# A change to a kernel

A Trainium2 kernel in raw Bass. Each change is traced through the code before it is run; then its result is given, and at the end why.

## The inputs

The reference program's inputs, by name, type and shape:

~~~text
x: float32 [64, 64, 128]
ctx_1024: float32 [64, 64, 128]
mask_Bx1x1xS2_bf1: bool [64, 1, 1, 64]
g_xattn: float32 [2]
g_ffn: float32 [2]
L0_xattn_Wq: float32 [128, 128]
L0_xattn_bq: float32 [128]
L0_xattn_Wqa: float32 [128, 16]
L0_xattn_bqa: float32 [16]
L0_xattn_Wk: float32 [128, 128]
L0_xattn_bk: float32 [128]
L0_xattn_Wka: float32 [128, 16]
L0_xattn_bka: float32 [16]
L0_xattn_Wv: float32 [128, 128]
L0_xattn_bv: float32 [128]
L0_xattn_Wt: float32 [128, 128]
L0_xattn_bt: float32 [128]
L0_xattn_Wp: float32 [128, 128]
L0_xattn_bp: float32 [128]
L0_ffn_W_router: float32 [128, 8]
L0_ffn_b_router: float32 [8]
L0_ffn_W1: float32 [8, 128, 512]
L0_ffn_b1: float32 [8, 512]
L0_ffn_W2: float32 [8, 512, 128]
L0_ffn_b2: float32 [8, 128]
L1_xattn_Wq: float32 [128, 128]
L1_xattn_Wk: float32 [128, 128]
L1_xattn_Wv: float32 [128, 128]
L1_xattn_Wo: float32 [128, 128]
L1_ffn_router_w: float32 [8, 128]
L1_ffn_w1: float32 [8, 128, 512]
L1_ffn_w2: float32 [8, 512, 128]
~~~

## The kernel

This version passes the check below. Parts that the changes do not touch are left out, as marked.

~~~python
from contextlib import ExitStack
import concourse.bass as bass
from concourse import mybir
ALU = mybir.AluOpType
ACT = mybir.ActivationFunctionType
F32 = mybir.dt.float32
F16 = mybir.dt.float16
U32 = mybir.dt.uint32
I32 = mybir.dt.int32
U8 = mybir.dt.uint8
AX = mybir.AxisListType.X
ds = bass.ds
P = 128
D = 128
SEQ = 64
NB = 64
NTOK = NB * SEQ
NT = NTOK // P
CT_TILES = 4
CHUNK = CT_TILES * P
NC = NTOK // CHUNK
NP = NC // 2
CB = CHUNK // SEQ
H, DH = 16, 8
HP = H // 2
HG = 4
E, FF, TOPK = 8, 512, 2
# ... lines 28 to 32 left out
TILES = (SLOTS // TILE + E, SLOTS // TILE)
# ... lines 34 to 43 left out
QK_SCALE = (float(DH) ** -0.5, 1.0)
MASKED = -60000.0
STORED = 32
# ... lines 47 to 49 left out
XS_LEAD = 8
# ... lines 51 to 54 left out
def build(nc, A, out):
    ctx = ExitStack()
    with ctx:
        def sb(name, shape, dt=F32):
            return ctx.enter_context(nc.sbuf_tensor(name, shape, dt))
        def sem(name):
            return ctx.enter_context(nc.semaphore(name))
# ... lines 62 to 65 left out
        mask_dram = nc.dram_tensor("mask_row", [NT, P], F16).ap()
        X = sb("X", [P, NT, D + E])
        XN = sb("XN", [P, NT, D])
        W = sb("W", [P, 11, D])
        wq, wqT, wk, wkT, wv, wtT, wp, wq1T, wk1T, wv1T, wo1T = (W[:, i, :] for i in range(11))
# ... lines 71 to 81 left out
        ident = sb("ident", [P, P])
# ... lines 83 to 99 left out
        rstd = sb("rstd", [P, NT])
        std = sb("std", [P, NT])
        lpart = sb("lpart", [P, CT_TILES, E])
        nwt = sb("nwt", [P, 2, 2 * CT_TILES])
# ... lines 104 to 118 left out
        zrow = sb("zrow", [P, ROW16], F16)
# ... lines 120 to 125 left out
        big1 = sb("big1", [P, 80, E])
# ... lines 127 to 140 left out
        mask16 = sb("mask16", [NT, P], F16)
# ... lines 142 to 147 left out
        def at(kb, shape, dt=F32):
            size = {F32: 4, U32: 4, F16: 2}[dt]
            n = 1
            for s in shape:
                n *= s
            a = int(kb * 256)
            assert a + n * size // 4 <= WORK // 4, (kb, shape)
            v = work[:, a:a + n * size // 4]
            if dt is not F32:
                v = v.bitcast(dt)
            names = "abcdef"[:len(shape)]
            if len(shape) > 1:
                v = v.rearrange(f"p ({' '.join(names)}) -> p {' '.join(names)}",
                                **{k: s for k, s in zip(names[1:], shape[1:])})
            return v
# ... lines 163 to 182 left out
        kb16 = at(84, [H])
# ... lines 184 to 186 left out
        smx = at(84.75, [H])
        ssum = at(84.85, [16])
        srec = at(84.95, [16])
# ... lines 190 to 196 stand in the diff
        yrow = at(18.5, [XS_LEAD, 2, D])
        yc = at(44, [4, CT_TILES, TOPK, D])
        fixs = at(104, [7, ROW16], F16)
        qmask = at(0, [2, HG, HG, CHUNK], F16)
        kmask = at(77.5, [2, HG, HG, CHUNK], F16)
# ... lines 202 to 211 stand in the diff
        v9 = at(68, [2, CT_TILES, H, 2, DH + 1])
        xnT1 = at(40, [2, CHUNK])
        q16 = [w[:, 2 * s * CHUNK:2 * (s + 1) * CHUNK].rearrange("p (h n) -> p h n", h=2)
               for w, s in ((w1l, 0), (w1l, 1), (w1h, 0), (w1h, 1), (w1h, 2), (w1h, 3), (w1l, 2), (w1l, 3))]
        k16 = at(28, [NC, 2, CHUNK], F16)
        pack_more = at(4, [2, CT_TILES, TOPK, ROW16], F16)
        w1raw1 = w2[:, 3 * HG * CHUNK // 2:3 * HG * CHUNK // 2 + 2 * FF].rearrange("p (u n) -> p u n", u=2)
        pexp = XN[:, NT // 2:NT, :].rearrange("p (u t) d -> p u (t d)", u=2)
        PS = ctx.enter_context(nc.psum_tensor("PS", [P, 8, 512], F32))
        PF = PS[:, :, :].rearrange("p b n -> p (b n)")
        def banks(b, n):
            return PF[:, b * 512:b * 512 + n]
        w_late = sem("w_late")
# ... lines 225 to 237 left out
        att_ps, x1_done = sem("att_ps"), sem("x1_done")
# ... lines 239 to 245 left out
        tails = sem("tails")
        zero, filled = sem("zero"), sem("filled")
# ... lines 248 to 253 left out
        ff = {k: [sem(f"f_{k}{u}") for u in range(n)] for k, n in
              (("xin", XS_LEAD), ("xT", 2), ("xT_sb", 2), ("up", 2), ("hid", 2), ("y", 2), ("yrow", 2), ("turn", 1),
               ("stored", XS_LEAD), ("biased", 1))}
        rounds = [TILES[l] // XS_LEAD for l in range(2)]
        before = [0, rounds[0]]
        y_sum = sem("y_sum")
        x_ff = [sem(f"x_ff{l}") for l in range(2)]
        xn3, x3t_ps, x3t_sb = sem("xn3"), sem("x3t_ps"), sem("x3t_sb")
        qk_ps, qk_hi, qk_lo = sem("qk_ps"), sem("qk_hi"), sem("qk_lo")
        qk_out = [sem(f"qk_out{u}") for u in range(2)]
        mask_rows, mask_T, mask_sb, mask_out = (sem(f"mask_{k}") for k in ("rows", "T", "sb", "out"))
        blank, xnT1_read = sem("blank"), sem("xnT1_read")
# ... lines 266 to 272 stand in the diff
        s_ps, s_max = sem("s_ps"), sem("s_max")
        n_ready, nT_ps, nT_sb = sem("n_ready"), sem("nT_ps"), sem("nT_sb")
# ... lines 275 to 277 left out
        stored = sem("stored")
        YC = (6, 4)
# ... lines 280 to 305 left out
        def pair(p):
            return slice(2 * p * CT_TILES, (2 * p + 2) * CT_TILES)
# ... lines 308 to 323 left out
        def slots(l, c):
            return tiles(c if l == 0 else c % 4)
# ... lines 326 to 342 left out
        q_out, Q_STORED = x_in, 3 * 16 + PART_STORES
        QK_LOADS = 3 + HG
# ... lines 345 to 351 stand in the diff
                .rearrange("p b (s n) -> p b s n", s=2)
        def by_bank(x):
# ... lines 354 to 357 left out
        GROUPS = (NP, NP + 1)
        ROUTE = {"norm": (12, 20, 28, 33, 36), "choose": (13, 21, 28, 34, 37), "normed": (14, 22, 29, 34, 37),
# ... lines 360 to 364 left out
        def max_stored(engine):
            for term in range(2):
                diag = nmax_dram[term].rearrange("j b n -> (j b) n")[0:HG * HG:HG + 1, :]
                engine.dma_start(diag.rearrange("j (m n) -> m j n", n=P), nmaxT[64 * term:64 * term + 64, :]).then_inc(n_out, 16)
# ... lines 369 to 372 left out
        WEIGHTED_PS, TURNED_PS, HEADS_PS = PS[:, 4, 0:HG * SEQ], PS[:, 4, 2 * P:3 * P], PS[:, 5, 0:H * (DH + 1)]
        @block.gpsimd
        def _(pool):
# ... lines 376 to 410 left out
            g.memset(zrow[:], 0.0).then_inc(zero, 1)
# ... lines 412 to 417 left out
            for e in range(2):
                g.dma_start(w1raw[:, e, :], A["w1_0"][e]).then_inc(w1_in[0][e], 16)
# ... lines 420 to 434 left out
            def experts(l):
                def step(i, q):
                    pool.wait_ge(ff["yrow"][q % 2], (i + before[l]) * (XS_LEAD // 2) + q // 2 + 1)
                    g.tensor_tensor(turn[:, q:q + 1], lane[0:1, :], lane[0:1, :], ALU.mult).then_inc(ff["turn"][0], 1)
                    for u in range(2):
                        g.indirect_dma_start(
                            ys[l], bass.IndirectOffsetOnAxis(xin[:, q, u, :].bitcast(U32)[:, D:D + 1], 0),
                            yrow[:, q, u, :], None).then_inc(ff["stored"][q], 16)
                expert_tiles(pool, l, step)
            pool.wait_ge(fold_in, 4)
            g.tensor_copy(X[:, :, D:DE], bc(crow_lg, 1, NT))
            for e in range(E):
# ... lines 447 to 451 left out
                g.dma_start(w1raw[:, e % 2, :], A["w1_0"][e]).then_inc(w1_in[0][e % 2], 16)
# ... lines 453 to 483 left out
        def load_rows(sp, l, i_tile, q):
            for u in range(2):
                r = sp.value_load(rows_i[0:1, ds(i_tile * 2 + u, 1)], min_val=0, max_val=XS_ROWS - P)
                sp.dma_start(xin[:, q, u, :].bitcast(U32), xs[l][ds(r, P), :]).then_inc(ff["xin"][q], 16)
# ... lines 488 to 493 left out
        def _(sp):
# ... lines 495 to 498 left out
            for c in range(NC):
                sp.dma_start(X[:, tiles(c), 0:D], x_rows[:, tiles(c), :]).then_inc(x_in[c], 16)
                sp.dma_start(ctx_tok[:, tiles(c), :], c_rows[:, tiles(c), :]).then_inc(x_in[c], 16)
                if c == 1:
                    sp.dma_start(W[:], A["W"].rearrange("w i o -> i w o")).then_inc(w_in, 16)
                    sp.dma_start(wa[:], A["wa"].rearrange("w i o -> i w o")).then_inc(w_in, 16)
                    sp.dma_start(wr[:], A["wr"].rearrange("w i o -> i w o")).then_inc(w_in, 16)
                    sp.dma_start(brb[:], A["br"].partition_broadcast(P)).then_inc(w_in, 16)
                    sp.dma_start(bcol[:], A["bcol"]).then_inc(w_in, 16)
                    sp.dma_start(bacol[:], A["bacol"]).then_inc(w_in, 16)
# ... lines 509 to 515 stand in the diff
            sp.wait_ge(zero, 1)
            sp.dma_start(nmax_dram.rearrange("t j b n -> (t j b n)").rearrange("(p m n) -> p m n", p=P, m=2),
                         bc(zrow[:, 0:D * 2], 1, 2)).then_inc(filled, 16)
            def keys_stored(c):
                sp.wait_ge(qk_lo, c + 1)
# ... lines 521 to 531 stand in the diff
                sp.wait_ge(*scattered(0, u))
            def experts(l):
                def step(i, q):
                    wait(sp, ff["stored"][q], (i + before[l]) * STORED)
                    load_rows(sp, l, i * XS_LEAD + q, q)
                for q in range(0 if l == 0 else HEAD, XS_LEAD):
                    step(0, q)
                with sp.Fori(1, rounds[l]) as i:
                    for q in range(XS_LEAD):
                        step(i, q)
                if l == 0:
                    for c in range(NC // 2, NC):
                        keys_stored(c)
                for q in range(XS_LEAD):
                    sp.wait_ge(ff["stored"][q], STORED * (before[l] + rounds[l]))
            def y_load(l, c):
                rows, s_, _ = y_slot(l, c)
                if c >= YC[l]:
# ... lines 550 to 556 stand in the diff
            sp.dma_start(q3[96:97, :, :, :].rearrange("p u r n -> p (u r n)").rearrange("p (m n) -> p m n", n=P),
# ... lines 558 to 565 stand in the diff
            def load_keys(c):
                u = c % 2
                sp.wait_ge(k_blank, u + 1)
                if c >= 2:
                    sp.wait_ge(s_ps, CT_TILES * (c - 1))
                if c >= 3:
                    sp.wait_ge(st_ps, CT_TILES * (c - 2))
                sp.dma_start(k3[0:QK_ROWS, c % 3, :, :], qk_dram[1][c]).then_inc(qk_in[u], 16)
                blocks(kmask, 1, c, qk_in[u])
                row = mask_dram[tiles(c), :].rearrange("s p -> (s p)").unsqueeze(0).unsqueeze(1)
                sp.dma_start(kmask[96:97, u, :, :, :].rearrange("o j r n -> o (j r) n"),
                             row.broadcast_to([1, H, CHUNK])).then_inc(qk_in[u], 16)
            def load_queries(c):
# ... lines 579 to 585 stand in the diff
            def load_max(c):
                sp.wait_ge(nT_sb, c + 1)
                sp.wait_ge(n_in, 16 * c)
                max_stored(sp)
                if c >= 2:
                    sp.wait_ge(st_ps, CT_TILES * (c - 1))
                sp.wait_ge(n_out, 32 * (c + 1))
                max_loaded(sp, c)
            def w1_load(e):
# ... lines 595 to 622 stand in the diff
                         A["w2_1"].rearrange("e (c p) d -> p e c d", p=P)).then_inc(w2_in, 16)
            sp.wait_ge(table, 2)
# ... lines 625 to 629 left out
            experts(1)
            for c in range(NC):
                y_load(1, c)
            sp.wait_ge(stored, 16 * NC)
        @block.tensor
        def _(pe):
            t = nc.tensor
            def mm(o, lhsT, rhs, start=True, stop=True):
                return t.matmul(o, lhsT, rhs, start=start, stop=stop, skip_group_check=True)
# ... lines 639 to 646 left out
            mm(PS[:, 5, D:D + 1], wa32[:, 0, :, :].rearrange("p j h -> p (j h)"), bcol[:, 0:1]).then_inc(fold_ps, 1)
            def q_logits(c):
# ... lines 649 to 651 left out
                mm(PS[j:j + 32, 6 + c // 4, :], wqqa, xnT[:, cols(c)]).then_inc(soft["logits"], 1)
# ... lines 653 to 676 left out
            def weights_transposed(r, a):
                pe.wait_ge(soft["weights"], 2 * r + a + 1)
                if (r, a) == (1, 1):
                    pe.wait_ge(x1_done, 3)
# ... lines 681 to 685 left out
            def pool_(r, a):
# ... lines 687 to 689 left out
                if (r, a) == (1, 1):
                    pe.wait_ge(x1_done, 4)
# ... lines 692 to 697 left out
                mm(PS[:, 4 + a, :], w, xp[:, a * 512:(a + 1) * 512]).then_inc(soft["projected"], 1)
# ... lines 699 to 744 left out
            def key_parts(c):
                pe.wait_ge(u_done, NC)
                if c >= 2:
                    pe.wait_ge(qk_lo, c - 1)
                mm(PS[:, BANK_K[c % 2], :], wk1T, ctT[:, cols(c)]).then_inc(qk_ps, 1)
# ... lines 750 to 773 left out
            def experts(l):
# ... lines 775 to 832 left out
                down(n - 1, XS_LEAD - 1, expert(TILES[l] - 1))
            experts(0)
            pe.wait_ge(mask_rows, 1)
            t.transpose(PS[:, 4, 0:NT], mask_f[:], ident[0:NT, 0:NT]).then_inc(mask_T, 1)
            def query_transposed(c):
# ... lines 838 to 863 stand in the diff
                    pe.wait_ge(qk_in[c % 2], 16 * QK_LOADS * (c // 2 + 1))
                if T >= 1:
                    pe.wait_ge(s_max, T)
                for b in range(2):
                    q_ = slice(s * P + b * SEQ, s * P + (b + 1) * SEQ)
                    for r in range(HG):
                        ins = mm(PF[b * SEQ:(b + 1) * SEQ, r * 256:(r + 1) * 256], q3[0:97, c % 2, r, q_],
                                 kmask[0:97, c % 2, :, r, q_])
                ins.then_inc(s_ps, 1)
            def scores_by_key(T):
                c, s = T // CT_TILES, T % CT_TILES
                if s == 0:
                    pe.wait_ge(qm_in[c % 2], 16 * HG * (c // 2 + 1))
# ... lines 877 to 885 left out
            def weigh(T):
                c, s = T // CT_TILES, T % CT_TILES
                pe.wait_ge(p_done, T + 1)
                if s == 0:
                    pe.wait_ge(v9_sb, c + 1)
# ... lines 891 to 911 left out
            def heads_transposed(T):
# ... lines 913 to 916 left out
                t.transpose(TURNED_PS, onorm, ident[:]).then_inc(oT_ps, 1)
            def project_heads(T):
                pe.wait_ge(oT_sb, T + 1)
                if T >= 1:
                    pe.wait_ge(x3_done, T)
# ... lines 922 to 936 stand in the diff
                    heads_by_query(g - 2)
                if 0 <= g - 3 < NT:
                    heads_transposed(g - 3)
                if 0 <= g - 4 < NT:
                    project_heads(g - 4)
# ... lines 942 to 952 stand in the diff
                    for s in range(CT_TILES):
                        T = k * CT_TILES + s
                        ins = mm(PS[:, 7, s * D:(s + 1) * D], ctT[:, T * P:(T + 1) * P], wv1T)
                    ins.then_inc(v9_ps, 1)
                for k in route_at("rank", g):
                    pe.wait_ge(v9_sb, min(2 * k + 5, NC))
                    route_rank(1, k)
            route_total(1)
            experts(1)
        @block.scalar
        def _(act):
# ... lines 964 to 966 left out
            def load(c):
                act.wait_ge(xt_ps, c + 1)
                a.activation(xnT[:, cols(c)], PS[:, XT_BANK[c], :], ACT.Copy).then_inc(xt_done, 1)
                act.wait_ge(c_ps, c + 1)
                a.activation(ctT[:, cols(c)], PS[:, CT_BANK[c], :], ACT.Copy).then_inc(c_done, 1)
            def fold_copied():
                act.wait_ge(fold_ps, 2)
                a.activation(foldT.rearrange("p i d -> p (i d)"), PS[:, 4, :], ACT.Copy).then_inc(gates, 1)
            def route_high(l, c):
# ... lines 976 to 978 left out
                a.activation(pack_of(l, c)[:, :, 0, 0:D], XN[:, slots(l, c), :], ACT.Copy).then_inc(pack_hi, 1)
            def route_copy(l, c):
                act.wait_ge(pack_lo, l * NC + c + 1)
                a.activation(pack_of(l, c)[:, :, 1, 0:2 * D], pack_of(l, c)[:, :, 0, 0:2 * D], ACT.Copy).then_inc(rt[l]["packed"], 1)
            def route_exp(l, p):
                act.wait_ge(gap, l * NP + p + 1)
                a.activation(wexp[:, group(l, p)], wdif[:, group(l, p)], ACT.Exp).then_inc(gap_exp, 1)
            for step, m, n in ORDER:
# ... lines 987 to 989 left out
                elif step == "exp":
                    act.wait_ge(soft["shifted"], 2 * m + n + 1)
                    a.activation(se[:, half], sl[:, half], ACT.Exp, scale=float(DH) ** -0.5).then_inc(soft["exp"], 1)
                elif step == "pooled":
                    act.wait_ge(soft["pooled"], 2 * m + n + 1)
                    a.activation(xp[:, half], PS[:, 2 + n, :], ACT.Copy).then_inc(soft["pooled_sb"], 1)
                elif step == "keys":
                    act.wait_ge(gsem["ps"], m + 1)
                    act.wait_ge(consts, 2)
                    a.activation(g32[:, m * NB // 2:(m + 1) * NB // 2, 0:H], PS[:, 2 + m, :].rearrange("p (b h) -> p b h", h=H),
                                 ACT.Copy).then_inc(gsem["sb"], 1)
                elif step == "fold" and m == 0:
                    fold_copied()
                elif step == "keyparts":
                    for c in (2 * m, 2 * m + 1):
                        act.wait_ge(qk_ps, c + 1)
                        act.wait_ge(soft["head_prod"], 4)
                        a.activation(k16[:, c, 0, :], PS[:, BANK_K[c % 2], :], ACT.Copy).then_inc(qk_hi, 1)
# ... lines 1008 to 1014 left out
            def experts(l):
                f, i0 = ff, before[l]
                act.wait_ge(table, l + 1)
                act.wait_ge(w_late, 16 * NL)
                def step(i, q):
                    v, m = q % 2, (i + i0) * (XS_LEAD // 2) + q // 2
                    act.wait_ge(f["up"][v], m + 1)
                    wait(act, f["y"][v], m)
                    b = 2 + 2 * v
                    if l == 0:
                        e = act.value_load(eidx_i[0:1, l, ds(i * XS_LEAD + q, 1)], min_val=0, max_val=E - 1)
                        for c in range(FC):
                            ins = a.activation(hid[:, v, c, :], PF[:, b * 512 + c * TILE:b * 512 + (c + 1) * TILE],
                                               ACT.Relu, bias=b1[:, ds(e * FC + c, 1)], scale=1 / WSCALE)
                    else:
                        ins = a.activation(hid[:, v, :, :].rearrange("p c n -> p (c n)"), banks(b, 1024),
                                           ACT.Gelu, scale=1 / WSCALE)
                    ins.then_inc(f["hid"][v], 1)
                expert_tiles(act, l, step)
            experts(0)
            act.wait_ge(mask_T, 1)
            a.activation(mask_bias[:], PS[:, 4, 0:NT], ACT.Copy).then_inc(mask_sb, 1)
            act.wait_ge(ff["stored"][XS_LEAD - 1], STORED * rounds[0])
            def blanked(m, s_):
                a.activation(m.rearrange("p j r n -> p (j r n)").rearrange("p (m n) -> p m n", n=2 * D),
# ... lines 1040 to 1057 stand in the diff
                if 0 <= T < NT:
                    act.wait_ge(st_ps, T + 1)
# ... lines 1060 to 1068 stand in the diff
                T = g - 3
                if 0 <= T < NT:
# ... lines 1071 to 1073 left out
                    a.activation(oT[:, T % 2, :], TURNED_PS, ACT.Copy).then_inc(oT_sb, 1)
                k = chunk_at(g, 3 - LEAD)
                if k is not None:
                    act.wait_ge(nT_ps, k + 1)
                    if k >= 1:
                        act.wait_ge(n_out, 32 * k)
                    a.activation(nmaxT, PS[:, 7, 0:P // 2].bitcast(F16), ACT.Copy).then_inc(nT_sb, 1)
                    if k == 0:
# ... lines 1082 to 1087 stand in the diff
                    act.wait_ge(blank, 1)
                    if k >= 2:
                        act.wait_ge(av_ps, CT_TILES * (k - 1))
                    for hb in range(2):
                        ph = slice(hb * 64, hb * 64 + 64)
                        ins = a.activation(v9[ph, k % 2, :, :, hb, 0:DH].rearrange("p s h d -> p (s h) d"),
                                           PS[ph, 7, :].rearrange("p (n d) -> p n d", d=DH), ACT.Copy)
                    ins.then_inc(v9_sb, 1)
                    if k == 0:
                        act.wait_ge(q_blank, 1)
# ... lines 1098 to 1106 left out
            for c in range(NC):
                act.wait_ge(x_ff[1], c + 1)
                act.dma_start(out_rows[:, tiles(c), :], X[:, tiles(c), 0:D]).then_inc(stored, 16)
        @block.vector
        def _(dve):
            n = [0]
            v_ = nc.vector
            def link(ins):
                n[0] += 1
                ins.then_inc(dve_step, 1)
# ... lines 1117 to 1127 stand in the diff
                x, y, z = nwt[:, 0, 0:w], rstd[:, t], nwt[:, 1, 0:w]
                link(v_.tensor_scalar(x, mv[:, t, 1], EPS, None, ALU.add))
                link(v_.tensor_scalar(y.bitcast(I32), x.bitcast(I32), -0.5, float(0x5F3759DF), ALU.mult, ALU.add))
                link(v_.scalar_tensor_tensor(out=z, in0=y, scalar=-0.5 * RS_SCALE, in1=y, op0=ALU.mult, op1=ALU.mult))
                link(tt(z, z, x, ALU.mult))
                link(v_.scalar_tensor_tensor(out=y, in0=z, scalar=1.5 * RS_SCALE, in1=y, op0=ALU.add, op1=ALU.mult))
                link(tt(z, y, y, ALU.mult))
# ... lines 1135 to 1140 stand in the diff
                    ins = v_.tensor_scalar(XN[:, slot + s, :], X[:, T, 0:D], mv[:, T, 0:1], rstd[:, T:T + 1],
                                           ALU.subtract, ALU.mult)
                    if s % CT_TILES == CT_TILES - 1:
# ... lines 1144 to 1150 stand in the diff
                o = slice(e * FF, (e + 1) * FF)
                link(v_.tensor_scalar(w1h[:, o], raw[:, e % 2, :], WSCALE, None, ALU.mult))
                v_.scalar_tensor_tensor(out=w1l[:, o], in0=raw[:, e % 2, :], scalar=WSCALE, in1=w1h[:, o],
                                        op0=ALU.mult, op1=ALU.subtract).then_inc(w1_lo[l], 1)
            def load(c):
# ... lines 1156 to 1160 left out
                if c == 0:
                    dve.wait_ge(w_in, 16 * NW)
                    dve.wait_ge(consts, 1)
                    v_.tensor_copy(wa32[:, :, :, 0:H], bc(wa[:], 2, 4)).then_inc(fold_in, 1)
# ... lines 1165 to 1185 left out
            def shift(r, a):
# ... lines 1187 to 1198 left out
                tt(g3, g3, bc(mx, 2, SEQ), ALU.subtract).then_inc(soft["shifted"], 1)
            def weights(r, a):
# ... lines 1201 to 1205 left out
                tt(e3, e3, bc(srec[:, g_], 2, SEQ), ALU.mult).then_inc(soft["weights"], 1)
# ... lines 1207 to 1215 left out
            def heads(r, a):
# ... lines 1217 to 1224 left out
                if r == 0:
                    tt(gp[:, b_, :], bc(wa[:, 1, :], 1, NB // 2), bc(pq[:, b_], 2, H), ALU.mult).then_inc(gsem["moving"], 1)
# ... lines 1227 to 1273 left out
            def route_rows(l, p):
                t = group(l, p)
                a_, b2 = rtmp[:, 0, 0:width(t), :], rtmp[:, 1:3, 0:width(t), :]
# ... lines 1277 to 1347 left out
            for step, m, a in ORDER:
# ... lines 1349 to 1368 left out
                elif step == "keyparts":
                    for c in (2 * m, 2 * m + 1):
                        dve.wait_ge(qk_hi, c + 1)
                        tt(k16[:, c, 1, :], PS[:, BANK_K[c % 2], :], k16[:, c, 0, :], ALU.subtract)\
                            .then_inc(qk_lo, 1)
# ... lines 1374 to 1377 left out
                elif step == "rows":
# ... lines 1379 to 1382 left out
                elif step == "scale":
                    scaled_values(m)
                elif step == "add":
# ... lines 1386 to 1392 stand in the diff
                f, i0 = ff, before[l]
                def parts(i, q):
                    v, m = q % 2, (i + i0) * (XS_LEAD // 2) + q // 2
                    dve.wait_ge(f["xT"][v], m + 1)
                    wait(dve, f["up"][v], m)
                    v_.tensor_copy(xgT[:, v, :, :].rearrange("p h n -> p (h n)"), PS[:, v, 0:TILE].bitcast(F16))\
                        .then_inc(f["xT_sb"][v], 1)
                def result(i, q):
                    v, m = q % 2, (i + i0) * (XS_LEAD // 2) + q // 2
                    dve.wait_ge(f["y"][v], m + 1)
                    if not (isinstance(i, int) and i + i0 == 0):
                        dve.wait_ge(f["turn"][0], (i + i0 - 1) * XS_LEAD + q + 1)
                        dve.wait_ge(f["stored"][q], (i + i0) * STORED)
                    y = PS[:, 6 + v, 0:2 * D].rearrange("p (u d) -> p u d", u=2)
                    if l == 0:
                        e = dve.value_load(eidx_i[0:1, l, ds(i * XS_LEAD + q, 1)], min_val=0, max_val=E - 1)
                        tt(yrow[:, q, :, :], y, bc(b2b[:, ds(e * D, D)], 1, 2), ALU.add).then_inc(f["biased"][0], 1)
                        dve.wait_ge(f["biased"][0], i * XS_LEAD + q + 1)
                        y = yrow[:, q, :, :]
                    for u in range(2):
                        w = xin[:, q, u, :].bitcast(F32)[:, D + 1:D + 2]
                        ins = v_.tensor_scalar(yrow[:, q, u, :], y[:, u, :], w, None, ALU.mult)
                    ins.then_inc(f["yrow"][v], 1)
                def round_(i, first, last):
                    for q in range(XS_LEAD):
                        if q < XS_LEAD - 1:
                            parts(i, q + 1)
                        elif not last:
                            parts(i + 1, 0)
                        if q >= 1:
                            result(i, q - 1)
                        elif not first:
                            result(i - 1, XS_LEAD - 1)
                rounds_ = TILES[l] // XS_LEAD
                parts(0, 0)
                round_(0, True, False)
                with dve.Fori(1, rounds_ - 1) as i:
                    round_(i, False, False)
                round_(rounds_ - 1, False, True)
                result(rounds_ - 1, XS_LEAD - 1)
            def combine(l, c):
                rows, s_, value = y_slot(l, c)
                x = X[:, tiles(c), 0:D]
                if l == 0:
                    dve.wait_ge(y_sum, c + 1)
                else:
                    dve.wait_ge(s_, value)
# ... lines 1440 to 1449 stand in the diff
            link(v_.tensor_scalar(mask_f[:], mask_f[:], -1.0, None, ALU.add))
            v_.tensor_scalar(mask_f[:], mask_f[:], BIG, None, ALU.mult).then_inc(mask_rows, 1)
            v_.tensor_scalar(wox[:], wox[:], gt[:, 1:2], None, ALU.mult)
            link(v_.memset(cum16[:], 0.0))
            link(v_.memset(v9, 0.0))
# ... lines 1455 to 1473 stand in the diff
                if 0 <= T < NT:
                    dve.wait_ge(o_ps, T + 1)
                    tt(X[:, T, :], X[:, T, :], PS[:, 6, 0:DE], ALU.add).then_inc(x3_done, 1)
                T = g - 3
                if 0 <= T < NT:
# ... lines 1479 to 1481 left out
                    if T >= 1:
                        dve.wait_ge(oT_ps, T)
# ... lines 1484 to 1502 stand in the diff
                    route_lg(1, k)
                for k in route_at("choose", g):
# ... lines 1505 to 1508 left out
                    route_rows(1, k)
                    route_weights(1, k)
# ... lines 1511 to 1518 stand in the diff
            route_table(1)
            experts(1)
            for c in range(NC):
                combine(1, c)
_OUT = ((NB, SEQ, D), "float32")
def kernel(**inputs):
# ... lines 1525 to 1553 left out
    A, feed = {}, {}
    for name, a in arrays.items():
        a = np.ascontiguousarray(a)
        feed[f"in_{name}"] = a
        A[name] = nc.dram_tensor(f"in_{name}", a.shape, mybir.dt.from_np(a.dtype), kind="ExternalInput").ap()
# ... lines 1559 to 1562 left out
~~~

## The check

Each version is built for the chip and then run in the instruction-level simulator with its race detector on. The run must end, and the outputs must be finite and agree with the reference within bounds. A version can fail by a data race, a semaphore race, a deadlock, NaN or inf, wrong values, a read of memory that it has not written, or a refusal by the build. The simulator fills memory that was never written with NaN and refuses most reads of bytes that still belong to an earlier tile. The race detector takes semaphore waits and drains, with what follows from them, as order. Queue order serves between TensorE's matmuls and transposes, except in the row-tile case below; on another engine it does not order a compute instruction's write after an earlier compute instruction's read, whatever the distance. It also counts as data races, when nothing orders them, two engines on one PSUM bank and 32-partition quadrant, reads included; two matmuls from different row tiles of one tiling mode into one bank and quadrant; and two Pool instructions in which different Q7 cores both read or both write the same 16 partitions, the cores being counted from each operand's start partition. A wait on an engine's compute instruction covers its earlier compute instructions. Most reads of SBUF or PSUM bytes last written under another tensor's name are refused, padding included.

## Change 1, to the kernel above

~~~diff
--- before.py
+++ after.py
@@ -190,7 +190,7 @@
         uT = at(85.5, [2, CHUNK])
         w1raw = at(90, [2, FF])
         padt = at(94, [E, 2, ROW16], F16)
-        b2b = at(104, [E * D])
+        b2b = at(44, [E * D])
         xin = at(0, [XS_LEAD, 2, ROW16], F16)
         xgT = at(8.25, [2, 2, TILE], F16)
         hid = at(10.25, [2, FC, TILE])
@@ -202,10 +202,11 @@
         oTs = at(44, [2, 4 * SEQ])
         q3 = at(32, [2, HG, CHUNK], F16)
         k3 = w2[:, 0:3 * HG * CHUNK // 2].bitcast(F16).rearrange("p (u r n) -> p u r n", u=3, r=HG)
-        rmaxq = at(48, [2, CT_TILES, H])
-        nmax = at(48.5, [CT_TILES * H])
-        nmax16 = at(48.75, [2, CT_TILES * H], F16)
-        nmaxT = at(49, [P], F16)
+        maxf = big1[:].rearrange("p a e -> p (a e)")
+        rmaxq = maxf[:, 0:128].rearrange("p (u s h) -> p u s h", u=2, s=CT_TILES)
+        nmax = maxf[:, 128:192]
+        nmax16 = maxf[:, 192:256].bitcast(F16).rearrange("p (u n) -> p u n", u=2)
+        nmaxT = maxf[:, 256:320].bitcast(F16)
         orec = at(49.25, [H])
         onorm = at(49.5, [H * DH])
         oT = at(50.5, [2, P])
@@ -266,7 +267,7 @@
         ones_in = sem("ones_in")
         qk_in = [sem(f"qk_in{u}") for u in range(2)]
         qm_in = [sem(f"qm_in{u}") for u in range(2)]
-        q_blank, k_blank = sem("q_blank"), sem("k_blank")
+        q_blank, q_blank1, k_blank = sem("q_blank"), sem("q_blank1"), sem("k_blank")
         n_out = sem("n_out")
         n_in = sem("n_in")
         v9_ps, v9_sb = sem("v9_ps"), sem("v9_sb")
@@ -345,7 +346,8 @@
         LEAD = 6
         G0, G1 = -LEAD - 2, NT + 10
         BANK_RANK = (6, 7)
-        BANK_Q, BANK_K, BANK_X3, BANK_LG = (2, 5), (4, 5), (3, 4), 6
+        BANK_K, BANK_LG = (4, 5), 6
+        BANK_X3, BANK_Q = (3, 4, 3, 4, 3, 4, 5, 7), (2, 5, 2, 5, 5, 7, 5, 7)
         RANK0, TOTAL0 = 320, 384
         def attended_ps(c):
             return banks(2 * (c % 2), 1024).rearrange("p (b n) -> p b n", b=2)[:, :, 0:2 * DEE]\
@@ -509,7 +511,6 @@
                     sp.dma_start(bpb[:], A["bp"].partition_broadcast(P)).then_inc(w_in, 16)
                     sp.dma_start(g4[:], A["g"].partition_broadcast(P)).then_inc(w_in, 16)
             sp.dma_start(b1[:], A["b1"]).then_inc(w_late, 16)
-            sp.dma_start(b2b, A["b2"].partition_broadcast(P)).then_inc(w_late, 16)
             sp.dma_start(mask_u8[:], A["mask"]).then_inc(w_late, 16)
             sp.dma_start(w2[:].rearrange("p (e c d) -> p e c d", e=E, c=FC),
                          A["w2_0"].rearrange("e (c p) d -> p e c d", p=P)).then_inc(w_late, 16)
@@ -521,11 +522,15 @@
                 parts_store(1, c, k16[:, c, :, :], qk_out[c % 2])
             for c in range(NC // 2):
                 keys_stored(c)
+            sp.wait_ge(x1_done, NC)
+            sp.dma_start(b2b, A["b2"].partition_broadcast(P)).then_inc(w_late, 16)
             sp.wait_ge(table, 1)
             sp.wait_ge(consts, 3)
             for e in range(E):
                 r = sp.value_load(tail_i[0:1, e:e + 1], min_val=0, max_val=XS_ROWS - TILE)
                 sp.dma_start(xs[0][ds(r, TILE), :].rearrange("(u p) n -> p u n", p=P), padt[:, e, :, :].bitcast(U32)).then_inc(tails, 16)
+            sp.wait_ge(mask_rows, 1)
+            sp.dma_start(mask_dram, mask16[:]).then_inc(mask_out, 16)
             sp.wait_ge(tails, 16 * E)
             sp.wait_ge(spare, 16)
             for u in range(4):
@@ -550,7 +555,7 @@
                     sp.wait_ge(x_ff[l], c - YC[l] + 1)
                 sp.dma_start(rows.rearrange("p s k d -> p s (k d)"), y_rows(l, c)).then_inc(s_, 16)
             experts(0)
-            for c in range(NC):
+            for c in range(YC[0]):
                 y_load(0, c)
             for u in range(2):
                 sp.wait_ge(qk_out[u], PART_STORES * (NC // 2))
@@ -558,8 +563,6 @@
                          bc(ones16[0:1, :], 1, 2 * HG * CHUNK // P)).then_inc(ones_in, 16)
             sp.dma_start(k3[96:104, :, :, :].rearrange("p u r n -> p (u r n)").rearrange("p (m n) -> p m n", n=P),
                          bc(ones16[0:8, :], 1, 3 * HG * CHUNK // P)).then_inc(ones_in, 16)
-            sp.wait_ge(mask_rows, 1)
-            sp.dma_start(mask_dram, mask16[:]).then_inc(mask_out, 16)
             def blocks(dst, which, c, s_):
                 for j in range(HG):
                     sp.dma_start(dst[j:QK_ROWS:HG, c % 2, j, :, :], qk_dram[which][c, j:QK_ROWS:HG]).then_inc(s_, 16)
@@ -579,7 +582,7 @@
                 sp.wait_ge(q_out[c], Q_STORED)
                 sp.dma_start(q3[0:QK_ROWS, c % 2, :, :], qk_dram[0][c]).then_inc(qk_in[c % 2], 16)
             def load_blocks(c):
-                sp.wait_ge(q_blank, c % 2 + 1)
+                sp.wait_ge((q_blank, q_blank1)[c % 2], 1)
                 if c >= 2:
                     sp.wait_ge(st_ps, CT_TILES * (c - 1))
                 blocks(qmask, 0, c, qm_in[c % 2])
@@ -595,28 +598,42 @@
                 if e >= 2:
                     sp.wait_ge(w1_lo[1], e - 1)
                 sp.dma_start(w1raw1[:, e % 2, :], A["w1_1"][e]).then_inc(w1_in[1][e % 2], 16)
-            sp.wait_ge(mask_out, 16)
-            sp.wait_ge(ones_in, 32)
-            for c in range(2):
-                load_keys(c)
-            for c in range(NC):
+            def queries_stored(c):
                 sp.wait_ge(qk_lo, NC + c + 1)
                 parts_store(0, c, q16[c], q_out[c])
-                if c == 1:
-                    for k in range(2):
-                        load_queries(k)
-                    load_blocks(0)
-                elif c == 3:
-                    load_blocks(1)
-            for c in range(NC):
+            sp.wait_ge(mask_out, 16)
+            load_keys(0)
+            y_load(0, 6)
+            y_load(0, 7)
+            load_keys(1)
+            queries_stored(0)
+            queries_stored(1)
+            sp.wait_ge(ones_in, 32)
+            load_queries(0)
+            load_queries(1)
+            load_blocks(0)
+            queries_stored(2)
+            load_keys(2)
+            load_queries(2)
+            queries_stored(3)
+            load_blocks(1)
+            queries_stored(4)
+            queries_stored(5)
+            w1_load(0)
+            for c in range(1, NC):
                 if c >= 2:
                     load_blocks(c)
-                if c >= 1:
-                    load_max(c)
+                load_max(c)
+                if c == 1:
+                    w1_load(1)
                 if c + 2 < NC:
                     load_keys(c + 2)
                     load_queries(c + 2)
-                w1_load(c)
+                if c == 1:
+                    queries_stored(6)
+                    queries_stored(7)
+                else:
+                    w1_load(c)
             sp.wait_ge(st_ps, NT)
             sp.wait_ge(w1_lo[1], E)
             sp.dma_start(w2[:].rearrange("p (e c d) -> p e c d", e=E, c=FC),
@@ -838,26 +855,33 @@
                 pe.wait_ge(xn3, c + 1)
                 if c >= 2:
                     pe.wait_ge(x3t_sb, c - 1)
+                if c >= 6:
+                    pe.wait_ge(qk_lo, NC + c - 1)
+                if c == 7:
+                    pe.wait_ge(nT_sb, 2)
                 for s in range(CT_TILES):
-                    ins = t.transpose(PS[:, BANK_X3[c % 2], s * P:(s + 1) * P], XN[:, c * CT_TILES + s, :], ident[:])
+                    ins = t.transpose(PS[:, BANK_X3[c], s * P:(s + 1) * P], XN[:, slots(1, c).start + s, :], ident[:])
                 ins.then_inc(x3t_ps, 1)
             def query_projected(c):
-                if c >= 2:
-                    pe.wait_ge(qk_lo, NC + c - 1)
+                if 2 <= c < 5:
+                    pe.wait_ge(qk_lo, NC + (0, 0, 1, 2, 4)[c])
+                if c == 5:
+                    pe.wait_ge(v9_sb, 1)
                 pe.wait_ge(x3t_sb, c + 1)
-                mm(PS[:, BANK_Q[c % 2], :], wq1T, xnT1[:, c % 2, :]).then_inc(qk_ps, 1)
+                mm(PS[:, BANK_Q[c], :], wq1T, xnT1[:, c % 2, :]).then_inc(qk_ps, 1)
                 for s in range(CT_TILES):
                     T = c * CT_TILES + s
                     ins = mm(PS[:, BANK_LG, T * E:(T + 1) * E], xnT1[:, c % 2, s * P:(s + 1) * P], wrc[:, 1, :])
                 ins.then_inc(xnT1_read, 1)
-            def query(p):
+            def queries_transposed(p):
                 query_transposed(2 * p)
                 query_transposed(2 * p + 1)
+            def queries_projected(p):
                 query_projected(2 * p)
                 query_projected(2 * p + 1)
             pe.wait_ge(mask_sb, 1)
-            for p in range(NP - 1):
-                query(p)
+            queries_transposed(0)
+            queries_projected(0)
             def scores(T):
                 c, s = T // CT_TILES, T % CT_TILES
                 if s == 0:
@@ -922,15 +946,20 @@
                 mm(PS[:, 6, 0:DE], oT[:, T % 2, :], wox[:]).then_inc(o_ps, 1)
             for g in range(G0, G1):
                 if 0 <= g < NT:
-                    if g == 0:
-                        pe.wait_ge(qk_lo, 2 * NC)
-                        pe.wait_ge(zero, 1)
-                        mm(WEIGHTED_PS, zrow[:, 0:P], zrow[:, 0:HG * SEQ])
                     scores_by_key(g)
+                if g == 0:
+                    queries_projected(2)
                 if 0 <= g + LEAD < NT:
                     scores(g + LEAD)
                 if g == -LEAD:
-                    query(NP - 1)
+                    queries_transposed(1)
+                if g == -1:
+                    queries_transposed(2)
+                if g == 1:
+                    pe.wait_ge(zero, 1)
+                    mm(WEIGHTED_PS, zrow[:, 0:P], zrow[:, 0:HG * SEQ])
+                if g == 2:
+                    pe.wait_ge(qk_lo, 2 * NC)
                 if 0 <= g - 1 < NT:
                     weigh(g - 1)
                 if 0 <= g - 2 < NT:
@@ -942,11 +971,18 @@
                 k = chunk_at(g, 3 - LEAD)
                 if k is not None:
                     pe.wait_ge(n_ready, k + 1)
+                    if k == 1:
+                        pe.wait_ge(qk_lo, NC + 6)
                     before_rank = (g - 15) // 8 + 1
                     if before_rank >= 1:
                         pe.wait_ge(rt[1]["rank_read"], before_rank)
                     t.transpose(PS[:, 7, 0:P // 2].bitcast(F16), nmax16.rearrange("p k n -> p (k n)"), ident16[:])\
                         .then_inc(nT_ps, 1)
+                if g == 3 - LEAD:
+                    queries_projected(1)
+                if g == 1:
+                    queries_transposed(3)
+                    queries_projected(3)
                 k = chunk_at(g, -2)
                 if k is not None:
                     pe.wait_ge(nT_sb, k + 1)
@@ -1040,18 +1076,21 @@
                              bc(zrow[:, 0:2 * D], 1, HG * HG * CHUNK // (2 * D)), ACT.Copy).then_inc(s_, 1)
             for u in range(2):
                 act.wait_ge(qk_out[u], PART_STORES * (NC // 2))
-            for u in range(2):
-                blanked(qmask[:, u, :, :, :], q_blank)
-            for p in range(NP):
+            blanked(qmask[:, 0, :, :, :], q_blank)
+            def queries_transposed(p):
                 for c in (2 * p, 2 * p + 1):
                     act.wait_ge(x3t_ps, c + 1)
                     if c >= 2:
                         act.wait_ge(xnT1_read, c - 1)
-                    a.activation(xnT1[:, c % 2, :], PS[:, BANK_X3[c % 2], :], ACT.Copy).then_inc(x3t_sb, 1)
+                    a.activation(xnT1[:, c % 2, :], PS[:, BANK_X3[c], :], ACT.Copy).then_inc(x3t_sb, 1)
+            def queries_high(p):
                 for c in (2 * p, 2 * p + 1):
                     act.wait_ge(qk_ps, NC + c + 1)
-                    a.activation(q16[c][:, 0, :], PS[:, BANK_Q[c % 2], :], ACT.Copy, scale=QK_SCALE[0])\
+                    a.activation(q16[c][:, 0, :], PS[:, BANK_Q[c], :], ACT.Copy, scale=QK_SCALE[0])\
                         .then_inc(qk_hi, 1)
+            queries_transposed(0)
+            queries_high(0)
+            queries_transposed(1)
             act.wait_ge(mask_sb, 1)
             for g in range(G0, G1):
                 T = g
@@ -1060,9 +1099,15 @@
                     if T >= 2:
                         act.wait_ge(av_ps, T - 1)
                     a.activation(pexp[:, T % 2, :], banks(2, 1024), ACT.Exp, bias=mask_bias[:, T:T + 1]).then_inc(p_done, 1)
+                if g == -1:
+                    queries_transposed(2)
+                if g == 0:
+                    queries_high(2)
                 T = g - 1
                 if 0 <= T < NT:
                     act.wait_ge(av_ps, T + 1)
+                    if T == 0:
+                        act.wait_ge(x_ff[0], 7)
                     if T >= 2:
                         act.wait_ge(head_ps, T - 1)
                     a.activation(oTs[:, T % 2, :], WEIGHTED_PS, ACT.Copy).then_inc(av_sb, 1)
@@ -1082,6 +1127,11 @@
                         act.wait_ge(nT_sb, 1)
                         act.wait_ge(filled, 16)
                         max_stored(act)
+                if g == 3 - LEAD:
+                    queries_high(1)
+                if g == 1:
+                    queries_transposed(3)
+                    queries_high(3)
                 k = chunk_at(g, -2)
                 if k is not None:
                     act.wait_ge(v9_ps, k + 1)
@@ -1117,11 +1167,12 @@
                 dve.wait_ge(dve_step, n[0])
             def tt(o, x, y, op):
                 return v_.tensor_tensor(o, x, y, op)
-            def norm_scale(t):
-                w = t.stop - t.start
+            def norm_stats(t):
                 for T in range(t.start, t.stop):
                     ins = v_.bn_stats(stats[:, T, :], X[:, T, 0:D])
                 link(ins)
+            def norm_root(t):
+                w = t.stop - t.start
                 for T in range(t.start, t.stop):
                     ins = v_.bn_aggr(mv[:, T, :], stats[:, T, :])
                 link(ins)
@@ -1135,6 +1186,11 @@
                 link(tt(z, z, x, ALU.mult))
                 link(v_.scalar_tensor_tensor(out=z, in0=z, scalar=-RS_MID, in1=z, op0=ALU.add, op1=ALU.mult))
                 link(v_.scalar_tensor_tensor(out=y, in0=z, scalar=RS_LOW, in1=y, op0=ALU.add, op1=ALU.mult))
+            def norm_scale(t):
+                norm_stats(t)
+                norm_root(t)
+            def norm_std(t):
+                tt(std[:, t], nwt[:, 0, 0:t.stop - t.start], rstd[:, t], ALU.mult)
             def norm_rows(t, slot, done):
                 for s in range(t.stop - t.start):
                     T = t.start + s
@@ -1144,7 +1200,7 @@
                         ins.then_inc(done, 1)
             def norm(t, slot, done):
                 norm_scale(t)
-                tt(std[:, t], nwt[:, 0, 0:t.stop - t.start], rstd[:, t], ALU.mult)
+                norm_std(t)
                 norm_rows(t, slot, done)
             def split_w1(l, raw, e):
                 dve.wait_ge(w1_in[l][e % 2], 16 * (e // 2 + 1))
@@ -1386,7 +1442,7 @@
                     residual(m)
             def parts_of_projection(c):
                 dve.wait_ge(qk_hi, NC + c + 1)
-                v_.scalar_tensor_tensor(out=q16[c][:, 1, :], in0=PS[:, BANK_Q[c % 2], :],
+                v_.scalar_tensor_tensor(out=q16[c][:, 1, :], in0=PS[:, BANK_Q[c], :],
                                         scalar=QK_SCALE[0], in1=q16[c][:, 0, :],
                                         op0=ALU.mult, op1=ALU.subtract).then_inc(qk_lo, 1)
             def experts(l):
@@ -1440,10 +1496,6 @@
                     link(tt(x, x, rows[:, :, 1, :], ALU.add))
                 tt(x, x, rows[:, :, 0, :], ALU.add).then_inc(x_ff[l], 1)
             dve.wait_ge(x1_done, NC)
-            v_.memset(kmask[:, 0, :, :, :], 0.0).then_inc(k_blank, 1)
-            experts(0)
-            dve.wait_ge(tails, 16 * E)
-            v_.memset(kmask[:, 1, :, :, :], 0.0).then_inc(k_blank, 1)
             dve.wait_ge(w_late, 16 * NL)
             link(v_.tensor_copy(mask_f[:], mask_u8[:]))
             v_.tensor_scalar(mask16[:], mask_f[:], -1.0, -MASKED, ALU.add, ALU.mult)
@@ -1455,19 +1507,66 @@
             for hb in range(2):
                 ins = v_.memset(v9[hb * 64:hb * 64 + 64, :, :, :, hb, DH:DH + 1].rearrange("p u s h n -> p (u s h) n"), 1.0)
             ins.then_inc(blank, 1)
-            for p in range(NP):
-                for c in (2 * p, 2 * p + 1):
-                    combine(0, c)
+            v_.memset(kmask[:, 0, :, :, :], 0.0).then_inc(k_blank, 1)
+            dve.wait_ge(tails, 16 * E)
+            v_.memset(kmask[:, 1, :, :, :], 0.0).then_inc(k_blank, 1)
+            experts(0)
+            for q in range(XS_LEAD):
+                dve.wait_ge(ff["stored"][q], STORED * rounds[0])
+            v_.memset(qmask[:, 1, :, :, :], 0.0).then_inc(q_blank1, 1)
+            def maxima(T):
+                c, s = T // CT_TILES, T % CT_TILES
+                dve.wait_ge(s_ps, T + 1)
+                v_.tensor_reduce(rmaxq[:, c % 2, s, :], banks(0, 1024).rearrange("p (h k) -> p h k", h=H),
+                                 AX, ALU.max).then_inc(s_max, 1)
+                if s == CT_TILES - 1:
+                    dve.wait_ge(s_max, T + 1)
+                    if c >= 1:
+                        dve.wait_ge(nT_ps, c)
+                    link(v_.tensor_scalar(nmax.rearrange("p (r s j) -> p s r j", j=HG, r=HG),
+                                          rmaxq[:, c % 2, :, :].rearrange("p s (r j) -> p s r j", r=HG),
+                                          -1.0, None, ALU.mult))
+                    link(v_.tensor_copy(nmax16[:, 0, :], nmax))
+                    tt(nmax16[:, 1, :], nmax, nmax16[:, 0, :], ALU.subtract).then_inc(n_ready, 1)
+            def query_rows(p):
+                if p >= 2:
+                    dve.wait_ge(x3t_ps, 2 * p - 2)
+                norm_std(pair(p))
+                norm_rows(pair(p), slots(1, 2 * p).start, xn3)
+            for p in range(2):
+                combine(0, 2 * p)
+                combine(0, 2 * p + 1)
                 dve.wait_ge(x_ff[0], 2 * p + 2)
-                norm(pair(p), pair(p).start, xn3)
-                if p >= 1:
-                    parts_of_projection(2 * p - 2)
-                    parts_of_projection(2 * p - 1)
-            for g in range(G0, G1):
-                k = g + LEAD - 1
-                if k in (0, 1):
-                    parts_of_projection(NC - 2 + k)
-                if k == 2:
+                norm_stats(pair(p))
+                if p == 1:
+                    parts_of_projection(0)
+                    parts_of_projection(1)
+                norm_root(pair(p))
+                if p == 1:
+                    maxima(0)
+                query_rows(p)
+            maxima(1)
+            combine(0, 4)
+            maxima(2)
+            combine(0, 5)
+            maxima(3)
+            dve.wait_ge(x_ff[0], 6)
+            norm_stats(pair(2))
+            maxima(4)
+            parts_of_projection(2)
+            parts_of_projection(3)
+            norm_root(pair(2))
+            maxima(5)
+            query_rows(2)
+            combine(0, 6)
+            combine(0, 7)
+            dve.wait_ge(x_ff[0], 8)
+            norm_stats(pair(3))
+            parts_of_projection(4)
+            parts_of_projection(5)
+            norm_root(pair(3))
+            for g in range(G1):
+                if g == 2:
                     dve.wait_ge(xnT1_read, NC)
                     tt(X[:, :, D:DE], PS[:, BANK_LG, 0:NT * E].rearrange("p (t e) -> p t e", e=E), bc(std[:], 2, E), ALU.mult)
                 T = g - 5
@@ -1484,19 +1583,12 @@
                     tt(onorm.rearrange("p (h d) -> p h d", d=DH), o[:, :, 0:DH], bc(orec, 2, DH), ALU.mult).then_inc(o_norm, 1)
                 T = g + LEAD
                 if 0 <= T < NT:
-                    c, s = T // CT_TILES, T % CT_TILES
-                    dve.wait_ge(s_ps, T + 1)
-                    v_.tensor_reduce(rmaxq[:, c % 2, s, :], banks(0, 1024).rearrange("p (h k) -> p h k", h=H),
-                                     AX, ALU.max).then_inc(s_max, 1)
-                    if s == CT_TILES - 1:
-                        dve.wait_ge(s_max, T + 1)
-                        if c >= 1:
-                            dve.wait_ge(nT_ps, c)
-                        link(v_.tensor_scalar(nmax.rearrange("p (r s j) -> p s r j", j=HG, r=HG),
-                                              rmaxq[:, c % 2, :, :].rearrange("p s (r j) -> p s r j", r=HG),
-                                              -1.0, None, ALU.mult))
-                        link(v_.tensor_copy(nmax16[:, 0, :], nmax))
-                        tt(nmax16[:, 1, :], nmax, nmax16[:, 0, :], ALU.subtract).then_inc(n_ready, 1)
+                    maxima(T)
+                if g == 0:
+                    query_rows(3)
+                if g == 1:
+                    parts_of_projection(6)
+                    parts_of_projection(7)
                 for k in route_at("norm", g):
                     dve.wait_ge(x3_done, group(1, k).stop)
                     norm_scale(group(1, k))
@@ -1511,8 +1603,8 @@
                 for c in route_at("pack", g):
                     route_pack(1, c)
                 k = chunk_at(g, 3)
-                if k == 0:
-                    for c in range(NC):
+                if k is not None and k % 2 == 0:
+                    for c in ((0, 2), (1, 3), (4, 6), (5, 7))[k // 2]:
                         dve.wait_ge(q_out[c], Q_STORED)
                 if k is not None:
                     split_w1(1, w1raw1, k)
~~~

### Trace

1. Hunks in order.
 - `b2b` moves from KiB 104 to KiB 44 of `work`.
 - `rmaxq`, `nmax`, `nmax16`, `nmaxT` move into `big1`.
 - New semaphore `q_blank1`.
 - `BANK_X3` and `BANK_Q` become eight-entry tables over PSUM banks 2, 3, 4, 5, 7.
 - SP: the `b2b` load goes after `x1_done`, the mask store goes before `experts(0)`, and query stores, key loads and w1 loads are interleaved.
 - PE: x3 transposes and query projections are spread over g = -6, -3, -1, 0, 1. The wait `qk_lo, 2 * NC` moves from g = 0 to g = 2.
 - ACT: the matching copies are spread. Only `qmask[:, 0]` is blanked there.
 - DVE: norm is split in two. Mask, `v9` and `kmask` work go before `experts(0)`, and `qmask[:, 1]` is blanked after it. `maxima` starts during the combines.
 - The `q_out` waits are split by chunk.

2. `b2b` covers 44..48 KiB. `yc` starts at 44 and `oTs` covers 44..46. SP issues the y loads only after `ff["stored"][q]` reaches its final value. Each such store follows `yrow`, which follows the `b2b` read, so the overlay closes. y chunk 6 is reloaded once `x_ff[0]` is at least 1. ACT writes `oTs` for T = 0 only after `act.wait_ge(x_ff[0], 7)`, so combine(0, 6) is done. `orec` and `onorm` follow combine(0, 7) on DVE, behind `dve.wait_ge(x_ff[0], 8)`. The occupants of 44..48 before `x1_done` are partly left out.

3. `big1` has 640 floats. The maxima use 0..320: 128 + 64 + 64 + 64. `nmax16` is 64 floats, or 128 fp16, split 2 x 64. `nmaxT` is 128 fp16. The writes and reads use the one tensor name `big1`. The shapes close.

4. Does the split norm keep `nwt[:, 0]` for `norm_std`? `norm_root(3)` is before the loop and `query_rows(3)` is at g = 0. The next `norm_scale` is at g = 12. Each `norm_stats` ends in `link`, a wait that covers the earlier reader of `nwt`. `std` is read at g = 2 behind `dve.wait_ge(xnT1_read, NC)`, which follows `xn3` 8. Closed.

5. XN slots: chunks 4 and 5 reuse tiles 0..7 behind `dve.wait_ge(x3t_ps, 2)`, and chunks 6 and 7 reuse tiles 8..15 behind `x3t_ps` 4. `pexp` holds tiles 16..31, disjoint from these. Closed.

6. Deadlock check.
 - DVE `maxima(0)` needs scores(0), hence `load_queries(0)`, hence `queries_stored(0)`, hence `parts_of_projection(0)`, which precedes it in DVE order.
 - PE at g = -1 needs `xn3` 6, after maxima(5). scores(5) is issued before that wait.
 - DVE parts 4 and 5 need the PE projections at g = 0 and ACT after exp(0). Neither needs maxima(6).
 - At g = 1 transpose k = 1 needs `n_ready` 2, from maxima(7), and scores(7) is issued before it.
 - SP `load_max(1)` needs `nT_sb` 2, given at ACT g = 1.
 - `w_late` needs `x1_done`, which DVE itself awaits before `w_late`.
 No cycle appears in the printed lines.

7. Banks 2 and 3 at g = 0. `scores_by_key(0)` fills what ACT reads as `banks(2, 1024)`. Bank 2 last held projection 2, read by ACT and by `parts_of_projection(2)`. PE at g = -1 waits for `xn3` 5, which DVE gives after parts 2 and 3. That bank closes.
 Bank 3 takes the transpose of chunk 4 at g = -1, since `BANK_X3[4]` is 3. ACT reads it with `a.activation(xnT1[:, c % 2, :], PS[:, BANK_X3[c], :], ACT.Copy).then_inc(x3t_sb, 1)`, raising `x3t_sb` to 5. PE waits in `query_transposed` only for `x3t_sb` 3 (c = 4) and 4 (c = 5). At g = 0 `scores_by_key(g)` comes first. `queries_projected(2)`, which waits for `x3t_sb` 5, comes after it.

8. Does another wait carry that order? The printed wait is `qm_in[0]`, from `load_blocks(0)`, which does not depend on the chunk 4 copy. The maximum of chunk 0 is stored by ACT at g = -3, before the ACT copy at g = -1. The rest of `scores_by_key` is left out, so an unseen wait is possible. The old line `pe.wait_ge(qk_lo, 2 * NC)` ahead of it did give the order, and it now stands at g = 2. On the printed lines PE writes bank 3 while ACT may still read it. The Trainium skill's PSUM page says that such an access by two engines to one bank and quadrant is a collision and is not arbitrated.

9. The remaining banks close.
 - Bank 5: c = 3 waits `qk_lo` NC+2, c = 4 waits NC+4, c = 6 transpose waits NC+5.
 - Bank 7: c = 5 waits `v9_sb` 1, nT k = 1 waits NC+6, c = 7 transpose waits `nT_sb` 2.
 - Bank 4: the zero matmul at g = 1 follows `x3t_sb` 6.
 - Bank 6: `project_heads(0)` follows `o_norm`, which follows the g = 2 read.

10. `qmask` spans 0..32 KiB, so `qmask[:, 1]` is 16..32. `k16` starts at 28 with 2 KiB per chunk, so key chunks 0 and 1 lie at 28..32. SP stores them by DMA with `parts_store(1, c, k16[:, c, :, :], qk_out[c % 2])`. In the old code ACT waited on both `qk_out` before blanking either half. Now DVE runs `v_.memset(qmask[:, 1, :, :, :], 0.0).then_inc(q_blank1, 1)` after waiting only for `ff["stored"][q]`. Does an expert store imply that the key stores have landed? The skill's DMA page says DMAs are not ordered except by completion semaphores. SP's printed `qk_out` wait is followed by nothing this memset awaits. The inside of `parts_store` is left out, but no printed line orders those DMA reads before the memset.

11. The `q_out` waits: experts 0 and 1 overwrite `q16` 0 and 2, experts 2 and 3 overwrite 1 and 3, experts 4 and 5 overwrite 4 and 6, experts 6 and 7 overwrite 5 and 7. The tuple matches. `kmask[:, 1]` at 93.5..109.5 waits for `tails`, which frees `padt`. The last reader of `fixs` at 104 is left out.

12. Weighing: step 10 (memset over key chunks whose store DMAs were not awaited) is met first. Step 8 (bank 3 overwritten before the ACT copy) comes next. Both are missing orders that the removed waits used to give, and a race detector reports them whatever the timing. The forecast is a data race, with the unseen lines as the remaining doubt.

Verdict before the run: it fails with a data race (chance of passing: 22 in 100).

### Result

The version failed with a data race.

~~~text
PsumBankConflict: PSUM bank conflict (core 0): Activation READ(PS) and the earlier PE WRITE(PS) both use PSUM bank 3, partitions 0-31, and nothing orders them: the earlier instruction is PE instruction #1423 and engine Activation is only synchronized with PE instructions through #1415.
Prior Instruction I-5653 :  PE Matmult out=[dt.float32@PS_set+1792:[[4096, 64], [1, 256]]] in=[dt.float16@work_set+1536:[[56064, 104], [2048, 4], [1, 64]], dt.float16@w2_set+1536:[[8192, 104], [1, 64]]] start_tensor_calc=True stop_tensor_calc=True tile_size=(128, 64) tile_position=(0, 0) 
Current Instruction I-10947 : ACT Activation wait:S[xnT1_read]>=3 out=[dt.float32@work_set+10240:[[28032, 128], [1, 512]]] in=[dt.float32@PS_set+1536:[[4096, 128], [1, 512]], 0, 1, 0] func=ActivationFunctionType.Copy  update:S[x3t_sb]++1
~~~

## Trying a fix

Step 8 found it. The PE write at PS+1792 is `scores_by_key(0)`, r = 3, in bank 3; the ACT read at PS+1536, waiting `xnT1_read` 3, is chunk 4's copy. Moving both `qk_lo, 2 * NC` and `queries_projected(2)`, with its `x3t_sb` 5 wait, behind that call removed the order; PE needs `x3t_sb` 5 before it.

~~~diff
--- before.py
+++ after.py
@@ -947,4 +947,6 @@
             for g in range(G0, G1):
                 if 0 <= g < NT:
+                    if g == 0:
+                        pe.wait_ge(x3t_sb, 5)
                     scores_by_key(g)
                 if g == 0:
~~~

The fifth `x3t_sb` increment is chunk 4's copy, so bank 3 is read before PE writes it. ACT makes that copy at g = -1 and needs only transposes and `xnT1_read` 3, all earlier on PE, so no cycle arises. The sixth increment follows on the same engine and cannot race the count. Step 10's memset precedes the reported instruction and drew no message. Later lines at g >= 1, partly left out, could still hide a second fault. Chance of passing: 68 in 100.

The patched version passed the check.

The pass confirms that the wait supplies the missing order; the patched version was not run on a chip. It cures the fault: PE writes bank 3 only after the fifth `x3t_sb` increment. It gives up the overlap of `scores_by_key(0)` with chunk 4's copy and keeps the `qk_lo, 2 * NC` wait at g = 2. The pass also ends the forecast's doubt about a second fault under this check.

## Why change 1 failed

The rule is in the Trainium skill's PSUM page and in the message: accesses of two engines to one bank and quadrant need an order. Before the change, the `x3t_sb` waits in `query_projected`, all ahead of g = 0 on PE, gave it, and `pe.wait_ge(qk_lo, 2 * NC)` at g = 0 implied it as well; the change put both behind `scores_by_key(0)`. That page says the chip does not arbitrate and that collisions corrupt data. A late copy could also read scores in place of transposed rows (not run), so a run on a chip can give wrong values.

The trace in hindsight. The verdict was right, and steps 7 and 8 reached the reported pair. Step 12 is false in "Step 10 (memset over key chunks whose store DMAs were not awaited) is met first": the message names bank 3. It is also false that "a race detector reports them whatever the timing", since the patched version keeps the `qmask[:, 1]` memset and its waits, and no race was reported there. For the same reason "Both are missing orders" does not hold of the memset under this check.

Step 10's overlap recounts correctly, 28..32 KiB, but its suspicion rested on left-out lines, inside `parts_store` among them. It also passed over an order within one ring: SP issues those key stores before the `xin` loads, and a later packet's write comes after an earlier packet's read. Whether the stores share the loads' rings, and which waits lead from the loads to the expert stores, rests on left-out lines. The pass settles the doubt for the check, not for a chip. Step 8's doubt about an unseen wait is settled: none gave the order.

To carry over. When a wait is moved later, list what its engine touches between the old and the new place, and find for each earlier conflicting access an order that remains. In PSUM any two engines' accesses to one bank and quadrant conflict, reads included.
